# A change to a kernel

A Trainium2 kernel in raw Bass. Each change is traced through the code before it is run; then its result is given, and at the end why.

## The inputs

From the reference program:

~~~python
kernel_name = 'mk_adj_resnorm_d4_adj_256_d4dc5c'
~~~

The reference program's inputs, by name, type and shape:

~~~text
x: float32 [4096, 256]
adj: float32 [4096, 4096]
L0_gnn_Wqkv: float32 [256, 768]
L0_gnn_bqkv: float32 [768]
L0_gnn_Wout: float32 [256, 256]
L0_gnn_bout: float32 [256]
L0_gnn_graph_bias: float32 [1, 1, 1]
L1_gnn_W: float32 [256, 256]
L1_gnn_a: float32 [512]
L2_gnn_W: float32 [256, 256]
L2_gnn_b: float32 [256]
L3_gnn_W: float32 [256, 256]
~~~

## The kernel

This version passes the check below. Parts that the changes do not touch are left out, as marked.

~~~python
from contextlib import ExitStack
import concourse.bass as bass
from concourse import mybir
F32 = mybir.dt.float32
F32R = mybir.dt.float32r
ALU = mybir.AluOpType
ACT = mybir.ActivationFunctionType
AX = mybir.AxisListType
P = 128
N = 4096
D = 256
H = 4
HD = D // H
NT = N // P
DH = D // P
BANK = 512
SCALE = HD ** -0.5
# ... lines 18 to 21 left out
LOWEST = -3.0e38
def wait(eng, sem, value):
    if isinstance(value, int) and value <= 0:
        return
    eng.wait_ge(sem, value)
# ... lines 27 to 35 left out
    def __init__(self, nc, ctx, phase, cleared=None):
        self.nc, self.ctx, self.phase = nc, ctx, phase
        self.cleared = cleared
        self.semaphores = []
    def sb(self, name, shape, dtype=F32):
        return self.ctx.enter_context(self.nc.sbuf_tensor(f"{self.phase}_{name}", shape, dtype))
    def ps(self, name, shape=(P, BANK)):
        return self.ctx.enter_context(self.nc.psum_tensor(f"{self.phase}_{name}", list(shape), F32))
    def sem(self, name):
        if self.cleared:
            return self.cleared.pop()
        made = self.nc.alloc_semaphore(f"{self.phase}_{name}")
        self.semaphores.append(made)
        return made
def tiles_of(dram):
    return dram.rearrange("(k p) d -> p k d", p=P)
# ... lines 52 to 58 left out
        self.tiles = tiles
# ... lines 60 to 70 left out
        self.norm_done = space.sem("ln_norm_done")
    def constants(self, pool):
        pool.memset(self.minus_half[:], -0.5).then_inc(self.half_made, 1)
    def statistics(self, dve, y, turn):
        for t in range(self.tiles):
            dve.bn_stats(self.stats[:, t, :], y[:, t, :]).then_inc(self.stats_done, 1)
        wait_apart(dve, self.stats_done, self.tiles * (turn + 1), self.passed)
        for t in range(self.tiles):
            dve.bn_aggr(self.mean_var[:, t, :], self.stats[:, t, :]).then_inc(self.mean_done, 1)
        dve.wait_ge(self.mean_done, self.tiles * (turn + 1))
        dve.tensor_scalar(self.var_eps[:], self.mean_var[:, :, 1], EPS, None, ALU.add)\
           .then_inc(self.var_done, 1)
    def power(self, pool, turn):
        if isinstance(turn, int) and turn == 0:
            pool.wait_ge(self.half_made, 1)
        pool.wait_ge(self.var_done, turn + 1)
        pool.tensor_tensor(self.rstd[:], self.var_eps[:], self.minus_half[:], ALU.pow)\
            .then_inc(self.rstd_done, 1)
    def normalise(self, dve, y, turn):
        dve.wait_ge(self.rstd_done, turn + 1)
        for t in range(self.tiles):
            dve.tensor_scalar(y[:, t, :], y[:, t, :], self.mean_var[:, t, 0:1], self.rstd[:, t:t + 1],
                              ALU.subtract, ALU.mult).then_inc(self.norm_done, 1)
def layer0_keys_values(nc, x, Wqkv, bqkv, kT, v_heads, value_stored):
    CT = 4
    CN = CT * P
    CHUNKS = N // CN
    x_tiles = tiles_of(x)
    w_rows = tiles_of(Wqkv)
    with ExitStack() as ctx:
        sp = Space(nc, ctx, "kv")
        ident = sp.sb("ident", [P, P])
# ... lines 103 to 109 left out
        turn_bank = [sp.ps(f"turn{i}") for i in range(DH)]
# ... lines 111 to 122 left out
        block = ctx.enter_context(nc.Block())
# ... lines 124 to 150 left out
        def _(pool):
            make_identity(pool, ident, ident_made)
            with pool.Fori(0, CHUNKS // 2) as i:
                for k in range(2):
                    u = 2 * i + k
                    for b in range(2):
                        pool.wait_ge(value_out[b], CT // 2 * (u + 1))
                    for h in range(H):
                        pool.dma_start(v_heads[h, :, bass.ds(u * CT, CT), :],
                                       v_out[:, k, :, h * HD:(h + 1) * HD]).then_inc(value_stored[k], 16)
# ... lines 161 to 194 left out
            def body(i):
                for k in range(2):
                    u = 2 * i + k
                    wait(act, x_turned, DH * u + 1)
                    wait(act, value_made[k], CT * i)
                    act.activation(xT[:, k, 0, :], turn_bank[0][:], ACT.Copy).then_inc(xT_ready[0], 1)
                    for h in range(H):
                        wait(act, key_made, H * u + h + 1)
                        act.activation(kT[:, h, bass.ds(u * CN, CN)], key_bank[h % 2][:], ACT.Identity,
                                       bias=bk[:, h:h + 1]).then_inc(key_hi, 1)
# ... lines 205 to 226 left out
def layer0_attention(nc, x, adj, Wqkv, bqkv, Wout, bout, graph_bias, kT, v_heads, x1, x1_stored):
    CT = 2
    CN = CT * P
    CHUNKS = N // CN
    PIECE = 1024
    PIECES = N // PIECE
    BEATS = CT * PIECES
    GROUP = NT // BEATS
# ... lines 235 to 237 left out
    BP = 512
    BIAS_LOAD = 10
    BIAS_BEATS = (12, 14, 15, 17, 18, 20, 21, 23)
    UNITS = H * CHUNKS
    x_tiles, adj_tiles, x1_tiles, w_rows = tiles_of(x), tiles_of(adj), tiles_of(x1), tiles_of(Wqkv)
    with ExitStack() as ctx:
        sp = Space(nc, ctx, "at")
# ... lines 245 to 256 left out
        ident = sp.sb("ident", [P, P])
# ... lines 258 to 265 left out
        ln = LayerNorm(sp, CT)
        score_bank = sp.ps("score", (P, PIECE))
        turn_bank = [sp.ps(f"turn{i}", (P, GROUP * CN)) for i in range(2)]
# ... lines 269 to 271 left out
        const_loaded = sp.sem("const_loaded")
# ... lines 273 to 292 left out
        projected = sp.sem("projected")
        acc_start = sp.sem("acc_start")
        acc_ready = sp.sem("acc_ready")
        block = ctx.enter_context(nc.Block())
        CONST_LOADS = 2 * DH + 2 + 2 * H + 1 + 1
# ... lines 298 to 354 left out
        def _(pool):
            make_identity(pool, ident, ident_made)
            ln.constants(pool)
            def finish(c):
                ln.power(pool, c)
                pool.wait_ge(ln.norm_done, CT * (c + 1))
                pool.dma_start(x1_tiles[:, bass.ds(c * CT, CT), :], acc[:]).then_inc(x1_stored, 16)
            finish(0)
            with pool.Fori(1, CHUNKS) as c:
                finish(c)
        @block.tensor
        def _(pe):
# ... lines 367 to 417 left out
            def project(s, h):
                pe.wait_ge(oT_ready, s + 1)
                for t in range(CT):
                    last = pe.matmul(mixed_bank[:, t * D:(t + 1) * D], oT[:, t * P:(t + 1) * P], wo[:, h, :],
                                     start=True, stop=True)
                last.then_inc(projected, 1)
# ... lines 424 to 432 left out
            def body(c, last):
                for h, j, at in beats():
                    s = H * c + h
                    before = unit_after(c, h, -1)
                    has_before = not is_first(c, h)
# ... lines 438 to 462 left out
        def _(act):
# ... lines 464 to 474 left out
            def exponentials(c, h, i):
# ... lines 476 to 481 left out
                part = probs[:, k, t, pp * PIECE:(pp + 1) * PIECE]
# ... lines 483 to 497 left out
            def body(c, last):
                for h, j, at in beats():
                    s = H * c + h
                    has_before = not is_first(c, h)
# ... lines 502 to 513 left out
        def _(dve):
# ... lines 515 to 518 left out
            def make_bias(c, i):
                t, pp = piece_at(i)
                dve.wait_ge(adj_loaded[i], 16 * (c + 1))
                for b in range(HALVES):
                    n = HALVES * (BEATS * c + i) + b
                    part = bias[:, t, pp * PIECE + b * BP:pp * PIECE + (b + 1) * BP]
# ... lines 525 to 535 left out
            def read_scores(c, h, i):
# ... lines 537 to 544 left out
                at = slice(pp * PIECE, (pp + 1) * PIECE)
                wait_apart(dve, score_made, BEATS * u + i + 1, passed)
                dve.tensor_tensor_reduce(out=probs[:, k, t, at], in0=score_bank[:], in1=bias[:, t, at],
                                         scale=SCALE, scalar=LOWEST, op0=ALU.add, op1=ALU.max,
# ... lines 549 to 583 left out
            def body(c, last):
                for h, j, at in beats():
                    s = H * c + h
                    before = unit_after(c, h, -1)
                    has_before = not is_first(c, h)
# ... lines 589 to 606 left out
            final = UNITS - 1
# ... lines 608 to 612 left out
def layer1_values(nc, x1, W, a, wh_hi, wh_lo, minus_src, dst_row, cleared):
    CT = 4
    CN = CT * P
    CHUNKS = N // CN
    x_tiles, w_rows = tiles_of(x1), tiles_of(W)
    with ExitStack() as ctx:
        sp = Space(nc, ctx, "wh", cleared)
        ident = sp.sb("ident", [P, P])
# ... lines 621 to 628 left out
        turn_bank = [sp.ps(f"turn{i}") for i in range(DH)]
# ... lines 630 to 637 left out
        hi_ready = sp.sem("hi_ready")
# ... lines 639 to 643 left out
        block = ctx.enter_context(nc.Block())
        @block.sync
        def _(sync):
# ... lines 647 to 659 left out
        def _(pool):
            make_identity(pool, ident, ident_made)
        @block.tensor
        def _(pe):
# ... lines 664 to 692 left out
        def _(act):
            def body(i):
                for k in range(2):
                    u = 2 * i + k
                    wait(act, x_turned, DH * u + 1)
                    wait(act, wh_made[k], CT * i)
                    act.activation(xT[:, k, 0, :], turn_bank[0][:], ACT.Copy).then_inc(xT_ready[0], 1)
                    for t in range(CT):
                        wait(act, wh_made[k], CT * i + t + 1)
                        act.activation(wh_hi[:, bass.ds((u * CT + t) * D, D)], wh_bank[t % 2][:, 0:D], ACT.Copy)\
                           .then_inc(hi_ready, 1)
                    wait(act, row_made, u + 1)
                    act.activation(dst_row[:, bass.ds(u * CN, CN)], row_bank[:], ACT.Copy).then_inc(row_ready, 1)
            first_and_rest(act, CHUNKS // 2, body)
        @block.vector
        def _(dve):
            dve.wait_ge(weights_loaded, 48)
            def body(i):
                for k in range(2):
# ... lines 712 to 717 left out
                    for t in range(CT):
                        wait(dve, hi_ready, CT * u + t + 1)
                        bank = wh_bank[t % 2][:, 0:D]
# ... lines 721 to 726 left out
                        at = bass.ds((u * CT + t) * D, D)
# ... lines 728 to 734 left out
                    for t in range(CT):
                        dve.tensor_copy(dst_wide[:, t, :], dst[:, t:t + 1].to_broadcast([P, P])).then_inc(wide_ready, 1)
            first_and_rest(dve, CHUNKS // 2, body)
class Aggregator:
    CT = 4
    CN = CT * P
    CHUNKS = N // CN
    STEPS = NT
    RING = 4
    LAG = 3
    def __init__(self, space, values_hi, values_lo, ident):
        self.values_hi, self.values_lo, self.ident = values_hi, values_lo, ident
        self.hi = space.sb("hi", [P, self.RING, self.CN], F32R)
        self.lo = space.sb("lo", [P, self.RING, self.CN], F32R)
        self.outT = space.sb("outT", [P, DH, self.CN])
        self.turn_bank = [space.ps(f"turn{i}") for i in range(self.RING)]
        self.out_bank = [space.ps(f"out{i}") for i in range(DH)]
        self.turned = space.sem("turned")
        self.hi_ready = space.sem("hi_ready")
        self.lo_ready = space.sem("lo_ready")
        self.multiplied = space.sem("multiplied")
        self.outT_ready = [space.sem(f"outT_ready{i}") for i in range(DH)]
    def turn(self, pe, c, step, weights):
        g, slot = self.STEPS * c + step, step % self.RING
        wait(pe, self.lo_ready, g - self.RING + 1)
        for t, block in enumerate(weights):
            last = pe.transpose(self.turn_bank[slot][:, t * P:(t + 1) * P], block, self.ident[:])
        last.then_inc(self.turned, 1)
    def multiply(self, pe, c, step, m):
        slot = step % self.RING
        pe.wait_ge(self.lo_ready, self.STEPS * c + step + 1)
        for half in range(DH):
            if step == 0:
                wait(pe, self.outT_ready[half], c)
            at = slice(m * D + half * P, m * D + (half + 1) * P)
            first, final = step == 0, step == self.STEPS - 1
            pe.matmul(self.out_bank[half][:], self.values_hi[:, at], self.hi[:, slot, :], start=first, stop=False)
            pe.matmul(self.out_bank[half][:], self.values_hi[:, at], self.lo[:, slot, :], start=False, stop=False)
            last = pe.matmul(self.out_bank[half][:], self.values_lo[:, at], self.hi[:, slot, :],
                             start=False, stop=final)
        last.then_inc(self.multiplied, 1)
    def read_hi(self, act, c, step):
        g, slot = self.STEPS * c + step, step % self.RING
        act.wait_ge(self.turned, g + 1)
        wait(act, self.multiplied, g - self.RING + 1)
        act.activation(self.hi[:, slot, :], self.turn_bank[slot][:], ACT.Copy).then_inc(self.hi_ready, 1)
    def read_lo(self, dve, c, step):
        g, slot = self.STEPS * c + step, step % self.RING
        dve.wait_ge(self.hi_ready, g + 1)
        dve.tensor_tensor(self.lo[:, slot, :], self.turn_bank[slot][:], self.hi[:, slot, :].bitcast(F32),
                          ALU.subtract).then_inc(self.lo_ready, 1)
    def keep_out(self, eng, copy, half, c, out_used):
        eng.wait_ge(self.multiplied, self.STEPS * (c + 1))
        wait(eng, out_used, c)
        copy(self.outT[:, half, :], self.out_bank[half][:]).then_inc(self.outT_ready[half], 1)
def paired_chunks(eng, body):
    pairs = Aggregator.CHUNKS // 2
    body(0, False)
    with eng.Fori(1, pairs - 1) as i:
        body(i, False)
    body(pairs - 1, True)
def layer1_attention(nc, x1, adj, wh_hi, wh_lo, minus_src, dst_row, inv_deg2, inv_deg3, x2, x2_stored, cleared):
    CT, CN, CHUNKS, STEPS, LAG = Aggregator.CT, Aggregator.CN, Aggregator.CHUNKS, Aggregator.STEPS, Aggregator.LAG
    UNITS = 4
# ... lines 799 to 803 left out
    TURN_SLOTS = ((2, 3, 0, 1), (2, 3, 4, 5))
    LOAD_SLOTS = ((0, 1, 2, 3), (4, 5, 2, 3))
    adj_tiles, x1_tiles, x2_tiles = tiles_of(adj), tiles_of(x1), tiles_of(x2)
    with ExitStack() as ctx:
        sp = Space(nc, ctx, "ga", cleared)
        unit = sp.sb("unit", [P, SLOTS, CT, UC])
        ident = sp.sb("ident", [P, P])
# ... lines 811 to 826 left out
        ag = Aggregator(sp, wh_hi, wh_lo, ident)
        ln = LayerNorm(sp, CT)
# ... lines 829 to 848 left out
        y_loaded = sp.sem("y_loaded")
        out_back = sp.sem("out_back")
        y_ready = sp.sem("y_ready")
        block = ctx.enter_context(nc.Block())
# ... lines 853 to 860 left out
        def mask(eng, c, i, k, n, t, masked, edges, passed, items):
            slot = LOAD_SLOTS[k][n]
            q = quarter(k, slot)
            at = items.index((n, t))
            wait_apart(eng, row_added, ITEMS * c + CT * n + t + 1, passed)
            eng.tensor_scalar(unit[:, slot, t, :], unit[:, slot, t, :], 0.0, NO_EDGE, ALU.is_le, ALU.mult)\
               .then_inc(masked, 1)
            wait_apart(eng, masked, len(items) * c + at + 1, passed)
            corner = k * CN + t * P
            part = unit[:, slot, t, corner:corner + P]
            eng.tensor_tensor(part, part, off_diag[:, bass.ds(q - i + UNITS - 1, 1), :].rearrange("p o m -> p (o m)"),
                              ALU.mult).then_inc(edges, 1)
        @block.sync
        def _(sync):
            def load(i, k, n):
                c = 2 * i + k
                slot = LOAD_SLOTS[k][n]
                if slot in (2, 3):
                    wait_apart(sync, ag.turned, STEPS * (c - 1) + US * (slot - 1), passed_sync)
                else:
                    wait_apart(sync, ag.turned, STEPS * (c - 1), passed_sync)
                q = quarter(k, slot)
                sync.dma_start(unit[:, slot, :, :], adj_tiles[:, bass.ds(c * CT, CT), q * UC:(q + 1) * UC])\
                    .then_inc(adj_loaded[slot], 16)
            for n in range(UNITS):
                load(0, 0, n)
            def body(i, last):
                for k in range(2):
                    c = 2 * i + k
                    nxt = following(i, k)
                    more = not (last and k == 1)
                    if more:
                        for n in range(UNITS - 1):
                            load(*nxt, n)
                    wait(sync, x2_stored, 16 * c)
                    sync.dma_start(y[:], x1_tiles[:, bass.ds(c * CT, CT), :]).then_inc(y_loaded, 16)
                    if more:
                        load(*nxt, UNITS - 1)
# ... lines 899 to 901 left out
        def _(pool):
# ... lines 903 to 907 left out
            pool.tensor_scalar(off_diag[:, UNITS - 1, :], ident[:], -1.0, 1.0, ALU.mult, ALU.add).then_inc(off_made, 1)
            pool.wait_ge(off_made, 2)
            pool.wait_ge(ln.half_made, 1)
            def degrees(c):
                pool.wait_ge(row_steps, 2 * c + 2)
                pool.tensor_tensor(inv_safe[:], row_safe[:], ln.minus_half[:], ALU.pow).then_inc(degree_power, 1)
# ... lines 914 to 922 left out
            def finish(c):
                ln.power(pool, c)
                pool.wait_ge(ln.norm_done, CT * (c + 1))
                pool.dma_start(x2_tiles[:, bass.ds(c * CT, CT), :], y[:]).then_inc(x2_stored, 16)
# ... lines 927 to 929 left out
            def body(i, last):
                for k in range(2):
                    c = 2 * i + k
                    if not (isinstance(c, int) and c == 0):
                        finish(c - 1)
                    if not (last and k == 1):
                        for n in range(UNITS - 1):
                            masks(*following(i, k), n)
                        degrees(c + 1)
# ... lines 939 to 941 left out
        def _(pe):
# ... lines 943 to 945 left out
            def back(c):
                for half in range(DH):
                    pe.wait_ge(ag.outT_ready[half], c + 1)
                wait(pe, y_ready, c)
                for t in range(CT):
                    for half in range(DH):
                        at = t % 2 * D + half * P
# ... lines 953 to 955 left out
            def body(i, last):
                for k in range(2):
                    c = 2 * i + k
                    has_before = not (isinstance(c, int) and c == 0)
                    for step in range(STEPS):
                        n, col = step // US, step % US * P
                        slot = TURN_SLOTS[k][n]
# ... lines 963 to 976 left out
        def _(act):
            def add_rows(i, k, n, t):
                c = 2 * i + k
                slot = LOAD_SLOTS[k][n]
                if t == 0:
                    act.wait_ge(adj_loaded[slot], load_times(k)[slot](i))
                if n == 0 and t == 0:
                    wait(act, row_summed, c)
                part = unit[:, slot, t, :]
                act.activation(part, part, ACT.Copy, accum_out=row_part[:, t, n:n + 1]).then_inc(row_added, 1)
            def exponentials(i, k, n, t):
# ... lines 988 to 992 left out
                part = unit[:, TURN_SLOTS[k][n], t, :]
                act.activation(part, part, ACT.Exp, bias=shift[:, t:t + 1], scale=1.0 - SLOPE,
                               accum_out=sum_part[:, t, n:n + 1]).then_inc(weight_ready, 1)
            def copy(out, in_):
                return act.activation(out, in_, ACT.Copy)
# ... lines 998 to 1002 left out
            def body(i, last):
                for k in range(2):
                    c = 2 * i + k
                    more = not (last and k == 1)
                    has_before = not (isinstance(c, int) and c == 0)
# ... lines 1008 to 1022 left out
            paired_chunks(act, body)
            ag.keep_out(act, copy, 0, CHUNKS - 1, out_back)
        @block.vector
        def _(dve):
            dve.wait_ge(off_made, 2)
            def start_rows(c):
                wait(dve, logit_ready, ITEMS * c)
                dve.tensor_copy(minus_s[:], minus_src[:, bass.ds(c * CT, CT)]).then_inc(minus_s_ready, 1)
            def masks(i, k, n, t):
                mask(dve, 2 * i + k, i, k, n, t, masked_dve, edges_dve, passed_dve, DVE_ITEMS)
            def read_max(i, k, n, t):
                c = 2 * i + k
                slot = LOAD_SLOTS[k][n]
                q = quarter(k, slot)
# ... lines 1037 to 1040 left out
                part = unit[:, slot, t, :]
                dve.tensor_tensor_reduce(out=part, in0=dst_row[:, q * UC:(q + 1) * UC], in1=part, scale=0.25,
                                         scalar=2 * NO_EDGE, op0=ALU.add, op1=ALU.max,
                                         accum_out=max_part[:, t, n:n + 1]).then_inc(max_read, 1)
            def make_shift(c):
# ... lines 1046 to 1049 left out
                dve.scalar_tensor_tensor(out=max_sum[:], in0=max_dst[:], scalar=4.0, in1=minus_s[:],
                                         op0=ALU.mult, op1=ALU.subtract).then_inc(max_steps, 1)
                dve.wait_ge(max_steps, 3 * c + 2)
                dve.scalar_tensor_tensor(out=max_leaky[:], in0=max_sum[:], scalar=SLOPE, in1=max_sum[:],
                                         op0=ALU.mult, op1=ALU.max).then_inc(max_steps, 1)
                dve.wait_ge(max_steps, 3 * c + 3)
                dve.scalar_tensor_tensor(out=shift[:], in0=minus_s[:], scalar=-1.0, in1=max_leaky[:],
                                         op0=ALU.mult, op1=ALU.subtract).then_inc(shift_ready, 1)
            def logits(i, k, n, t):
                slot = TURN_SLOTS[k][n]
                q = quarter(k, slot)
                part = unit[:, slot, t, :]
                dve.scalar_tensor_tensor(out=part, in0=dst_row[:, q * UC:(q + 1) * UC], scalar=minus_s[:, t:t + 1],
                                         in1=part, op0=ALU.max, op1=ALU.add).then_inc(logit_ready, 1)
            def add_row_parts(c):
# ... lines 1065 to 1067 left out
                dve.tensor_reduce(row_sum[:], row_part[:], AX.X, ALU.add).then_inc(row_summed, 1)
# ... lines 1069 to 1071 left out
                dve.tensor_tensor(row_safe[:], row_sum[:], no_row[:], ALU.add).then_inc(row_steps, 1)
            def invert_sums(c):
                dve.wait_ge(weight_ready, ITEMS * (c + 1))
                wait(dve, y_ready, c)
                dve.tensor_reduce(sum_all[:], sum_part[:], AX.X, ALU.add).then_inc(sum_ready, 1)
                dve.wait_ge(sum_ready, c + 1)
                dve.reciprocal(inv_sum[:], sum_all[:]).then_inc(inv_ready, 1)
            def add_out(c):
                dve.wait_ge(out_back, c + 1)
                dve.wait_ge(y_loaded, 16 * (c + 1))
                dve.wait_ge(inv_ready, c + 1)
                for t in range(CT):
                    last = dve.scalar_tensor_tensor(out=y[:, t, :], in0=back_bank[t // 2][:, t % 2 * D:(t % 2 + 1) * D],
                                                    scalar=inv_sum[:, t:t + 1], in1=y[:, t, :],
                                                    op0=ALU.mult, op1=ALU.add)
                last.then_inc(y_ready, 1)
                dve.wait_ge(y_ready, c + 1)
                ln.statistics(dve, y, c)
# ... lines 1090 to 1092 left out
            for n in range(UNITS):
# ... lines 1094 to 1104 left out
            def body(i, last):
                for k in range(2):
                    c = 2 * i + k
                    more = not (last and k == 1)
                    has_before = not (isinstance(c, int) and c == 0)
                    nxt = following(i, k)
                    for step in range(STEPS):
                        ag.read_lo(dve, c, step)
                        if step == 2 and has_before:
                            ag.keep_out(dve, dve.tensor_copy, 1, c - 1, out_back)
# ... lines 1115 to 1117 left out
                                logits(i, k, 1 + item // CT, item % CT)
                        if step == 7 and has_before:
                            add_out(c - 1)
                        if step == 12:
                            if has_before:
                                ln.normalise(dve, y, c - 1)
                            invert_sums(c)
                        if not more:
                            continue
                        if step == 8:
                            start_rows(c + 1)
                        for n, t in MASKS.get(step, ()):
                            masks(*nxt, n, t)
                        for n, t in MAXIMA.get(step, ()):
                            read_max(*nxt, n, t)
                        if step == 27:
                            add_row_parts(c + 1)
                        if step == 30:
                            make_shift(c + 1)
                        if step == 31:
                            for t in range(CT):
                                logits(*nxt, 0, t)
            paired_chunks(dve, body)
            ag.keep_out(dve, dve.tensor_copy, 1, CHUNKS - 1, out_back)
            add_out(CHUNKS - 1)
            ln.normalise(dve, y, CHUNKS - 1)
def clear(nc, semaphores):
    with nc.Block() as block:
        @block.gpsimd
        def _(pool):
            for semaphore in semaphores:
                pool.sem_clear(semaphore)
def scaled_rows(nc, phase, x, inv_deg, rows_hi, rows_lo, cleared=None):
    CT = 4
    CHUNKS = NT // CT
    x_tiles = tiles_of(x)
    with ExitStack() as ctx:
        sp = Space(nc, ctx, phase, cleared)
        xs = sp.sb("xs", [P, 2, CT, D])
        scaled = sp.sb("scaled", [P, 2, CT * D])
        x_loaded = [sp.sem(f"x_loaded{k}") for k in range(2)]
        row_scaled = [sp.sem(f"row_scaled{k}") for k in range(2)]
        hi_ready = sp.sem("hi_ready")
        lo_ready = [sp.sem(f"lo_ready{k}") for k in range(2)]
        block = ctx.enter_context(nc.Block())
        @block.sync
        def _(sync):
            for u in range(CHUNKS):
                k = u % 2
                wait(sync, row_scaled[k], CT * (u // 2))
                sync.dma_start(xs[:, k, :, :], x_tiles[:, u * CT:(u + 1) * CT, :]).then_inc(x_loaded[k], 16)
        @block.scalar
        def _(act):
            for u in range(CHUNKS):
                k = u % 2
                act.wait_ge(row_scaled[k], CT * (u // 2 + 1))
                act.activation(rows_hi[:, u * CT * D:(u + 1) * CT * D], scaled[:, k, :], ACT.Copy).then_inc(hi_ready, 1)
        @block.vector
        def _(dve):
            def split(u):
                k = u % 2
                at = slice(u * CT * D, (u + 1) * CT * D)
                dve.wait_ge(hi_ready, u + 1)
                dve.tensor_tensor(rows_lo[:, at], scaled[:, k, :], rows_hi[:, at].bitcast(F32), ALU.subtract)\
                   .then_inc(lo_ready[k], 1)
            for u in range(CHUNKS):
                k = u % 2
                dve.wait_ge(x_loaded[k], 16 * (u // 2 + 1))
                wait(dve, lo_ready[k], u // 2)
                for t in range(CT):
                    dve.tensor_scalar(scaled[:, k, t * D:(t + 1) * D], xs[:, k, t, :],
                                      inv_deg[:, u * CT + t:u * CT + t + 1], None, ALU.mult).then_inc(row_scaled[k], 1)
# ... lines 1190 to 1208 stand in the diff
        scale = sp.sb("scale", [P, CT])
        ag = Aggregator(sp, rows_hi, rows_lo, ident)
        ln = LayerNorm(sp, CT)
        rows_bank = [sp.ps(f"rows{i}") for i in range(2)]
        ident_made = sp.sem("ident_made")
        const_loaded = sp.sem("const_loaded")
# ... lines 1215 to 1220 stand in the diff
        relu_ready = sp.sem("relu_ready")
# ... lines 1222 to 1237 stand in the diff
                for k in range(2):
# ... lines 1239 to 1249 stand in the diff
            ln.constants(pool)
            def finish(c):
                ln.power(pool, c)
                pool.wait_ge(ln.norm_done, CT * (c + 1))
                pool.dma_start(next_tiles[:, bass.ds(c * CT, CT), :], y[:]).then_inc(next_stored, 16)
            finish(0)
            with pool.Fori(1, CHUNKS) as c:
                finish(c)
        @block.tensor
# ... lines 1259 to 1271 stand in the diff
                wait(pe, y_ready, c)
                for t in range(CT):
                    for half in range(DH):
                        last = pe.matmul(rows_bank[t // 2][:, t % 2 * D:(t % 2 + 1) * D],
                                         ag.outT[:, half, t * P:(t + 1) * P], w[:, half, :],
                                         start=half == 0, stop=half == DH - 1)
                last.then_inc(projected, 1)
            def body(i, last):
                for k in range(2):
                    c = 2 * i + k
                    has_before = not (isinstance(c, int) and c == 0)
                    for step in range(STEPS):
# ... lines 1284 to 1289 stand in the diff
                        elif has_before:
                            ag.multiply(pe, c - 1, STEPS + step - LAG, STEPS + step - LAG)
                        if step == 6 and has_before:
                            project(c - 1)
            paired_chunks(pe, body)
            for step in range(STEPS - LAG, STEPS):
                ag.multiply(pe, CHUNKS - 1, step, step)
            project(CHUNKS - 1)
        @block.scalar
# ... lines 1299 to 1310 stand in the diff
            ag.keep_out(act, copy, 0, CHUNKS - 1, projected)
# ... lines 1312 to 1321 stand in the diff
                dve.tensor_copy(scale[:], inv_deg[:, bass.ds(c * CT, CT)]).then_inc(scale_ready, 1)
# ... lines 1323 to 1334 stand in the diff
                ln.statistics(dve, y, c)
            def body(i, last):
                for k in range(2):
                    c = 2 * i + k
                    has_before = not (isinstance(c, int) and c == 0)
                    for step in range(STEPS):
                        ag.read_lo(dve, c, step)
                        if step == 2 and has_before:
                            ag.keep_out(dve, dve.tensor_copy, 1, c - 1, projected)
                        if step == 9 and has_before:
                            add_rows(c - 1)
                        if step == 13 and has_before:
                            ln.normalise(dve, y, c - 1)
            paired_chunks(dve, body)
# ... lines 1349 to 1362 stand in the diff
        used = layer0_attention(nc, x, adj, Wqkv, bqkv, Wout, bout, graph_bias, kT, v_heads, x1, x1_stored)
    clear(nc, used)
    with ExitStack() as ctx:
        inv_deg2 = ctx.enter_context(nc.sbuf_tensor("inv_deg2", [P, NT], F32))
        inv_deg3 = ctx.enter_context(nc.sbuf_tensor("inv_deg3", [P, NT], F32))
        values_hi = ctx.enter_context(nc.sbuf_tensor("values_hi", [P, NT * D], F32R))
        values_lo = ctx.enter_context(nc.sbuf_tensor("values_lo", [P, NT * D], F32R))
        with ExitStack() as inner:
            minus_src = inner.enter_context(nc.sbuf_tensor("minus_src", [P, NT], F32))
            dst_row = inner.enter_context(nc.sbuf_tensor("dst_row", [P, N], F32))
# ... lines 1373 to 1381 stand in the diff
    import numpy as np
    from concourse import bacc
    from concourse.bass_utils import run_bass_kernel_spmd
    nc = bacc.Bacc("TRN2", target_bir_lowering=False, num_devices=1)
    arrays, args = {}, []
    for name in _INPUTS:
        a = np.ascontiguousarray(inputs[name])
        arrays[f"in_{name}"] = a
        args.append(nc.dram_tensor(f"in_{name}", a.shape, mybir.dt.from_np(a.dtype), kind="ExternalInput").ap())
    out = nc.dram_tensor("out", [N, D], F32, kind="ExternalOutput").ap()
    build(nc, *args, out)
    result = run_bass_kernel_spmd(nc, [arrays], core_ids=[0])
    return result.results[0]["out"]
~~~

## The check

Each version is built for the chip and then run in the instruction-level simulator with its race detector on. The run must end, and the outputs must be finite and agree with the reference within bounds. A version can fail by a data race, a semaphore race, a deadlock, NaN or inf, wrong values, a read of memory that it has not written, or a refusal by the build. The simulator fills memory that was never written with NaN and refuses most reads of bytes that still belong to an earlier tile. The race detector takes semaphore waits and drains, with what follows from them, as order. Queue order serves between TensorE's matmuls and transposes, except in the row-tile case below; on another engine it does not order a compute instruction's write after an earlier compute instruction's read, whatever the distance. It also counts as data races, when nothing orders them, two engines on one PSUM bank and 32-partition quadrant, reads included; two matmuls from different row tiles of one tiling mode into one bank and quadrant; and two Pool instructions in which different Q7 cores both read or both write the same 16 partitions, the cores being counted from each operand's start partition. A wait on an engine's compute instruction covers its earlier compute instructions. Most reads of SBUF or PSUM bytes last written under another tensor's name are refused, padding included.

## Change 1, to the kernel above

~~~diff
--- before.py
+++ after.py
@@ -1190,19 +1190,22 @@
                 if u:
                     split(u - 1)
             split(CHUNKS - 1)
-def graph_convolution(nc, phase, x, adj, W, b, inv_deg, rows_hi, rows_lo, x_next, next_stored, cleared=None):
+def graph_convolution(nc, phase, x, adj, W, b, inv_deg, rows_hi, rows_lo, x_next, next_stored, adjT, adjT_stored):
     CT, CN, CHUNKS, STEPS, LAG = Aggregator.CT, Aggregator.CN, Aggregator.CHUNKS, Aggregator.STEPS, Aggregator.LAG
     UNITS = 4
     UC = N // UNITS
     US = UC // P
+    KEPT = 4
+    SETS = STEPS // KEPT
+    KEEP_SLOTS = 3
     adj_tiles, x_tiles, next_tiles, w_rows = tiles_of(adj), tiles_of(x), tiles_of(x_next), tiles_of(W)
-    linear = b is not None
     with ExitStack() as ctx:
-        sp = Space(nc, ctx, phase, cleared)
+        sp = Space(nc, ctx, phase)
         unit = sp.sb("unit", [P, UNITS, CT, UC])
         ident = sp.sb("ident", [P, P])
+        kept = sp.sb("kept", [P, KEEP_SLOTS, KEPT * CN])
         w_in = sp.sb("w_in", [P, DH, D])
-        w = sp.sb("w", [P, DH, D]) if linear else w_in
+        w = sp.sb("w", [P, DH, D])
         b_rows = sp.sb("b_rows", [P, D])
         y = sp.sb("y", [P, CT, D])
         relu = sp.sb("relu", [P, CT, D])
@@ -1215,6 +1218,7 @@
         w_turned = sp.sem("w_turned")
         w_ready = sp.sem("w_ready")
         adj_loaded = [sp.sem(f"adj_loaded{i}") for i in range(UNITS)]
+        tile_kept = sp.sem("tile_kept")
         y_loaded = sp.sem("y_loaded")
         projected = sp.sem("projected")
         scale_ready = sp.sem("scale_ready")
@@ -1222,16 +1226,19 @@
         bias_added = sp.sem("bias_added")
         y_ready = sp.sem("y_ready")
         block = ctx.enter_context(nc.Block())
-        CONST_LOADS = 1 + linear
+        CONST_LOADS = 2
         @block.sync
         def _(sync):
             def load(c, q):
                 wait(sync, ag.turned, STEPS * (c - 1) + US * (q + 1))
                 sync.dma_start(unit[:, q, :, :], adj_tiles[:, bass.ds(c * CT, CT), q * UC:(q + 1) * UC])\
                     .then_inc(adj_loaded[q], 16)
+            def store(c, n, slot):
+                g = SETS * c + n
+                sync.wait_ge(tile_kept, KEPT * (g + 1))
+                sync.dma_start(adjT[:, bass.ds(g * KEPT * CN, KEPT * CN)], kept[:, slot, :]).then_inc(adjT_stored, 16)
             sync.dma_start(w_in[:], w_rows).then_inc(const_loaded, 16)
-            if linear:
-                sync.dma_start(b_rows[:], b.rearrange("(o d) -> o d", o=1).to_broadcast([P, D])).then_inc(const_loaded, 16)
+            sync.dma_start(b_rows[:], b.rearrange("(o d) -> o d", o=1).to_broadcast([P, D])).then_inc(const_loaded, 16)
             for q in range(UNITS):
                 load(0, q)
             def body(i, last):
@@ -1239,11 +1246,13 @@
                     c = 2 * i + k
                     wait(sync, next_stored, 16 * c)
                     sync.dma_start(y[:], x_tiles[:, bass.ds(c * CT, CT), :]).then_inc(y_loaded, 16)
-                    if not (last and k == 1):
-                        for q in range(UNITS):
-                            load(c + 1, q)
+                    for n in range(SETS):
+                        if not (last and k == 1) and n % 2 == 1:
+                            load(c + 1, n // 2)
+                        store(c, n, n % KEEP_SLOTS)
             paired_chunks(sync, body)
             sync.wait_ge(next_stored, 16 * CHUNKS)
+            sync.wait_ge(adjT_stored, 16 * SETS * CHUNKS)
         @block.gpsimd
         def _(pool):
             make_identity(pool, ident, ident_made)
@@ -1259,13 +1268,12 @@
         def _(pe):
             pe.wait_ge(ident_made, 2)
             pe.wait_ge(const_loaded, 16 * CONST_LOADS)
-            if linear:
-                for half in range(DH):
-                    for out in range(DH):
-                        last = pe.transpose(rows_bank[half][:, out * P:(out + 1) * P],
-                                            w_in[:, out, half * P:(half + 1) * P], ident[:])
-                    last.then_inc(w_turned, 1)
-                pe.wait_ge(w_ready, DH)
+            for half in range(DH):
+                for out in range(DH):
+                    last = pe.transpose(rows_bank[half][:, out * P:(out + 1) * P],
+                                        w_in[:, out, half * P:(half + 1) * P], ident[:])
+                last.then_inc(w_turned, 1)
+            pe.wait_ge(w_ready, DH)
             def project(c):
                 for half in range(DH):
                     pe.wait_ge(ag.outT_ready[half], c + 1)
@@ -1284,6 +1292,7 @@
                         q, col = step // US, step % US * P
                         if step % US == 0:
                             pe.wait_ge(adj_loaded[q], 16 * (c + 1))
+                        wait(pe, tile_kept, STEPS * c + step - ag.RING + 1)
                         ag.turn(pe, c, step, [unit[:, q, t, col:col + P] for t in range(CT)])
                         if step >= LAG:
                             ag.multiply(pe, c, step - LAG, step - LAG)
@@ -1299,12 +1308,19 @@
         def _(act):
             def copy(out, in_):
                 return act.activation(out, in_, ACT.Copy)
+            def keep_tile(c, step):
+                n, part = step // KEPT, step % KEPT
+                if part == 0:
+                    wait(act, adjT_stored, 16 * (SETS * c + n - KEEP_SLOTS + 1))
+                act.activation(kept[:, n % KEEP_SLOTS, part * CN:(part + 1) * CN], ag.turn_bank[step % ag.RING][:], ACT.Copy)\
+                   .then_inc(tile_kept, 1)
             def body(i, last):
                 for k in range(2):
                     c = 2 * i + k
                     has_before = not (isinstance(c, int) and c == 0)
                     for step in range(STEPS):
                         ag.read_hi(act, c, step)
+                        keep_tile(c, step)
                         if step == 2 and has_before:
                             ag.keep_out(act, copy, 0, c - 1, projected)
             paired_chunks(act, body)
@@ -1312,10 +1328,9 @@
         @block.vector
         def _(dve):
             dve.wait_ge(const_loaded, 16 * CONST_LOADS)
-            if linear:
-                for half in range(DH):
-                    dve.wait_ge(w_turned, half + 1)
-                    dve.tensor_copy(w[:, half, :], rows_bank[half][:, 0:D]).then_inc(w_ready, 1)
+            for half in range(DH):
+                dve.wait_ge(w_turned, half + 1)
+                dve.tensor_copy(w[:, half, :], rows_bank[half][:, 0:D]).then_inc(w_ready, 1)
             def add_rows(c):
                 dve.wait_ge(projected, c + 1)
                 dve.wait_ge(y_loaded, 16 * (c + 1))
@@ -1323,12 +1338,8 @@
                 dve.wait_ge(scale_ready, c + 1)
                 for t in range(CT):
                     rows = rows_bank[t // 2][:, t % 2 * D:(t % 2 + 1) * D]
-                    if linear:
-                        dve.scalar_tensor_tensor(out=relu[:, t, :], in0=rows, scalar=scale[:, t:t + 1], in1=b_rows[:],
-                                                 op0=ALU.mult, op1=ALU.add).then_inc(relu_ready, 1)
-                    else:
-                        dve.tensor_scalar(relu[:, t, :], rows, scale[:, t:t + 1], 0.0, ALU.mult, ALU.max)\
-                           .then_inc(relu_ready, 1)
+                    dve.scalar_tensor_tensor(out=relu[:, t, :], in0=rows, scalar=scale[:, t:t + 1], in1=b_rows[:],
+                                             op0=ALU.mult, op1=ALU.add).then_inc(relu_ready, 1)
                 dve.wait_ge(relu_ready, CT * (c + 1))
                 dve.tensor_tensor(y[:], y[:], relu[:], ALU.add).then_inc(y_ready, 1)
                 dve.wait_ge(y_ready, c + 1)
@@ -1349,14 +1360,176 @@
             ag.keep_out(dve, dve.tensor_copy, 1, CHUNKS - 1, projected)
             add_rows(CHUNKS - 1)
             ln.normalise(dve, y, CHUNKS - 1)
+def turned_convolution(nc, phase, x, adjT, W, inv_deg, rows_hi, rows_lo, x_next, next_stored):
+    CT, CN, CHUNKS, STEPS = Aggregator.CT, Aggregator.CN, Aggregator.CHUNKS, Aggregator.STEPS
+    KEPT = 4
+    SETS = STEPS // KEPT
+    PAIR = 2
+    PAIRS = STEPS // PAIR
+    RING = 4
+    x_tiles, next_tiles, w_rows = tiles_of(x), tiles_of(x_next), tiles_of(W)
+    with ExitStack() as ctx:
+        sp = Space(nc, ctx, phase)
+        tiles = sp.sb("tiles", [P, SETS, KEPT * CN])
+        hi = sp.sb("hi", [P, RING, PAIR * CN], F32R)
+        lo = sp.sb("lo", [P, RING, PAIR * CN], F32R)
+        w = sp.sb("w", [P, DH, D])
+        outT = sp.sb("outT", [P, DH, CN])
+        y = sp.sb("y", [P, CT, D])
+        relu = sp.sb("relu", [P, CT, D])
+        scale = sp.sb("scale", [P, CT])
+        ln = LayerNorm(sp, CT)
+        out_bank = [[sp.ps(f"out{k}_{i}") for i in range(DH)] for k in range(2)]
+        rows_bank = [sp.ps(f"rows{i}") for i in range(2)]
+        const_loaded = sp.sem("const_loaded")
+        tiles_loaded = [sp.sem(f"tiles_loaded{n}") for n in range(SETS)]
+        hi_ready = sp.sem("hi_ready")
+        lo_ready = sp.sem("lo_ready")
+        multiplied = sp.sem("multiplied")
+        outT_ready = [sp.sem(f"outT_ready{i}") for i in range(DH)]
+        y_loaded = sp.sem("y_loaded")
+        projected = sp.sem("projected")
+        scale_ready = sp.sem("scale_ready")
+        relu_ready = sp.sem("relu_ready")
+        y_ready = sp.sem("y_ready")
+        block = ctx.enter_context(nc.Block())
+        @block.sync
+        def _(sync):
+            def load(c, n):
+                wait(sync, lo_ready, PAIRS * (c - 1) + (n + 1) * KEPT // PAIR)
+                sync.dma_start(tiles[:, n, :], adjT[:, bass.ds((SETS * c + n) * KEPT * CN, KEPT * CN)])\
+                    .then_inc(tiles_loaded[n], 16)
+            sync.dma_start(w[:], w_rows).then_inc(const_loaded, 16)
+            for n in range(SETS):
+                load(0, n)
+            def body(i, last):
+                for k in range(2):
+                    c = 2 * i + k
+                    wait(sync, next_stored, 16 * c)
+                    sync.dma_start(y[:], x_tiles[:, bass.ds(c * CT, CT), :]).then_inc(y_loaded, 16)
+                    if not (last and k == 1):
+                        for n in range(SETS):
+                            load(c + 1, n)
+            paired_chunks(sync, body)
+            sync.wait_ge(next_stored, 16 * CHUNKS)
+        @block.gpsimd
+        def _(pool):
+            ln.constants(pool)
+            def finish(c):
+                ln.power(pool, c)
+                pool.wait_ge(ln.norm_done, CT * (c + 1))
+                pool.dma_start(next_tiles[:, bass.ds(c * CT, CT), :], y[:]).then_inc(next_stored, 16)
+            finish(0)
+            with pool.Fori(1, CHUNKS) as c:
+                finish(c)
+        @block.tensor
+        def _(pe):
+            pe.wait_ge(const_loaded, 16)
+            def multiply(c, k, pair):
+                slot = pair % RING
+                pe.wait_ge(lo_ready, PAIRS * c + pair + 1)
+                for part in range(PAIR):
+                    m = PAIR * pair + part
+                    block_hi = hi[:, slot, part * CN:(part + 1) * CN]
+                    block_lo = lo[:, slot, part * CN:(part + 1) * CN]
+                    first, final = m == 0, m == STEPS - 1
+                    for half in range(DH):
+                        if first:
+                            wait(pe, outT_ready[half], c - 1)
+                        at = slice(m * D + half * P, m * D + (half + 1) * P)
+                        bank = out_bank[k][half]
+                        pe.matmul(bank[:], rows_hi[:, at], block_hi, start=first, stop=False)
+                        pe.matmul(bank[:], rows_hi[:, at], block_lo, start=False, stop=False)
+                        last = pe.matmul(bank[:], rows_lo[:, at], block_hi, start=False, stop=final)
+                last.then_inc(multiplied, 1)
+            def project(c):
+                for half in range(DH):
+                    pe.wait_ge(outT_ready[half], c + 1)
+                wait(pe, y_ready, c)
+                for t in range(CT):
+                    for half in range(DH):
+                        last = pe.matmul(rows_bank[t // 2][:, t % 2 * D:(t % 2 + 1) * D],
+                                         outT[:, half, t * P:(t + 1) * P], w[:, half, :],
+                                         start=half == 0, stop=half == DH - 1)
+                last.then_inc(projected, 1)
+            def body(i, last):
+                for k in range(2):
+                    c = 2 * i + k
+                    has_before = not (isinstance(c, int) and c == 0)
+                    for pair in range(PAIRS):
+                        multiply(c, k, pair)
+                        if pair == 2 and has_before:
+                            project(c - 1)
+            paired_chunks(pe, body)
+            project(CHUNKS - 1)
+        def keep_out(eng, copy, half, c, k):
+            eng.wait_ge(multiplied, PAIRS * (c + 1))
+            wait(eng, projected, c)
+            copy(outT[:, half, :], out_bank[k][half][:]).then_inc(outT_ready[half], 1)
+        @block.scalar
+        def _(act):
+            def copy(out, in_):
+                return act.activation(out, in_, ACT.Copy)
+            def body(i, last):
+                for k in range(2):
+                    c = 2 * i + k
+                    has_before = not (isinstance(c, int) and c == 0)
+                    for pair in range(PAIRS):
+                        g, n = PAIRS * c + pair, pair * PAIR // KEPT
+                        act.wait_ge(tiles_loaded[n], 16 * (c + 1))
+                        wait(act, multiplied, g - RING + 1)
+                        part = pair * PAIR % KEPT * CN
+                        act.activation(hi[:, pair % RING, :], tiles[:, n, part:part + PAIR * CN], ACT.Copy)\
+                           .then_inc(hi_ready, 1)
+                        if pair == 1 and has_before:
+                            keep_out(act, copy, 0, c - 1, 1 - k)
+            paired_chunks(act, body)
+            keep_out(act, copy, 0, CHUNKS - 1, 1)
+        @block.vector
+        def _(dve):
+            def add_rows(c):
+                dve.wait_ge(projected, c + 1)
+                dve.wait_ge(y_loaded, 16 * (c + 1))
+                dve.tensor_copy(scale[:], inv_deg[:, bass.ds(c * CT, CT)]).then_inc(scale_ready, 1)
+                dve.wait_ge(scale_ready, c + 1)
+                for t in range(CT):
+                    rows = rows_bank[t // 2][:, t % 2 * D:(t % 2 + 1) * D]
+                    dve.tensor_scalar(relu[:, t, :], rows, scale[:, t:t + 1], 0.0, ALU.mult, ALU.max)\
+                       .then_inc(relu_ready, 1)
+                dve.wait_ge(relu_ready, CT * (c + 1))
+                dve.tensor_tensor(y[:], y[:], relu[:], ALU.add).then_inc(y_ready, 1)
+                dve.wait_ge(y_ready, c + 1)
+                ln.statistics(dve, y, c)
+            def body(i, last):
+                for k in range(2):
+                    c = 2 * i + k
+                    has_before = not (isinstance(c, int) and c == 0)
+                    for pair in range(PAIRS):
+                        g, n = PAIRS * c + pair, pair * PAIR // KEPT
+                        dve.wait_ge(hi_ready, g + 1)
+                        part = pair * PAIR % KEPT * CN
+                        dve.tensor_tensor(lo[:, pair % RING, :], tiles[:, n, part:part + PAIR * CN],
+                                          hi[:, pair % RING, :].bitcast(F32), ALU.subtract).then_inc(lo_ready, 1)
+                        if pair == 1 and has_before:
+                            keep_out(dve, dve.tensor_copy, 1, c - 1, 1 - k)
+                        if pair == 5 and has_before:
+                            add_rows(c - 1)
+                        if pair == 7 and has_before:
+                            ln.normalise(dve, y, c - 1)
+            paired_chunks(dve, body)
+            keep_out(dve, dve.tensor_copy, 1, CHUNKS - 1, 1)
+            add_rows(CHUNKS - 1)
+            ln.normalise(dve, y, CHUNKS - 1)
 def build(nc, x, adj, Wqkv, bqkv, Wout, bout, graph_bias, W1, a1, W2, b2, W3, out):
     v_heads = nc.dram_tensor("v_heads", [H, P, NT, HD], F32, kind="Internal").ap()
     x1 = nc.dram_tensor("x1", [N, D], F32, kind="Internal").ap()
     x2 = nc.dram_tensor("x2", [N, D], F32, kind="Internal").ap()
     x3 = nc.dram_tensor("x3", [N, D], F32, kind="Internal").ap()
+    adjT = nc.dram_tensor("adjT", [P, N * N // P], F32, kind="Internal").ap()
     value_stored = [nc.alloc_semaphore(f"value_stored{k}") for k in range(2)]
     x1_stored, x2_stored = nc.alloc_semaphore("x1_stored"), nc.alloc_semaphore("x2_stored")
     x3_stored, out_stored = nc.alloc_semaphore("x3_stored"), nc.alloc_semaphore("out_stored")
+    adjT_stored = nc.alloc_semaphore("adjT_stored")
     with ExitStack() as ctx:
         kT = ctx.enter_context(nc.sbuf_tensor("kT", [P, H, N], F32R))
         layer0_keys_values(nc, x, Wqkv, bqkv, kT, v_heads, value_stored)
@@ -1373,9 +1546,10 @@
             layer1_values(nc, x1, W1, a1, values_hi, values_lo, minus_src, dst_row, used)
             layer1_attention(nc, x1, adj, values_hi, values_lo, minus_src, dst_row, inv_deg2, inv_deg3, x2, x2_stored, used)
         scaled_rows(nc, "s2", x2, inv_deg2, values_hi, values_lo)
-        graph_convolution(nc, "g2", x2, adj, W2, b2, inv_deg2, values_hi, values_lo, x3, x3_stored)
+        graph_convolution(nc, "g2", x2, adj, W2, b2, inv_deg2, values_hi, values_lo, x3, x3_stored,
+                          adjT, adjT_stored)
         scaled_rows(nc, "s3", x3, inv_deg3, values_hi, values_lo)
-        graph_convolution(nc, "g3", x3, adj, W3, None, inv_deg3, values_hi, values_lo, out, out_stored)
+        turned_convolution(nc, "g3", x3, adjT, W3, inv_deg3, values_hi, values_lo, out, out_stored)
 _INPUTS = ["x", "adj", "L0_gnn_Wqkv", "L0_gnn_bqkv", "L0_gnn_Wout", "L0_gnn_bout", "L0_gnn_graph_bias",
            "L1_gnn_W", "L1_gnn_a", "L2_gnn_W", "L2_gnn_b", "L3_gnn_W"]
 def kernel(**inputs):
~~~

### Trace

1. The hunks, in order.
 - The `graph_convolution` signature drops `cleared`, requires `b`, and gains `adjT, adjT_stored`. It adds SBUF `kept` [128, 3, 2048] and gives `w` a separate buffer always.
 - New semaphore `tile_kept`; `CONST_LOADS = 2`.
 - Sync: new `store`; loads are interleaved with stores; final wait on `adjT_stored`.
 - PE: the weight turn is unconditional; there is a new `tile_kept` wait before `ag.turn`.
 - ACT: new `keep_tile`, which reads `turn_bank` and writes `kept`.
 - DVE: the linear form only.
 - New `turned_convolution`: `tiles`, `hi`, `lo`, four out banks, two row banks, eight load semaphores.
 - `build`: DRAM `adjT` [128, 131072], semaphore `adjT_stored`, and g3 calls the new function.

2. Space. In g2, per partition: values 64 KiB, unit 64, kept 24, ident 0.5, w_in and w 4, b_rows 1, y and relu 8, aggregator hi/lo/outT 20. That is about 185.5 KiB plus small tensors, under roughly 208 KiB. In g3: values 64, tiles 64, hi and lo 32, w 2, outT 4, y and relu 8, about 174 KiB. PSUM in g2 is 4 turn + 2 out + 2 rows = 8 banks, and in g3 4 + 2 = 6. Both fit.

3. Weights. With `b` given, `linear` was true before, so g2 keeps the same turn, copy and `w_ready` wait. The two constant loads give 32, and both PE and DVE wait for 32. In g3 `w` is loaded directly, a wait of 16 covers the one load, and ReLU goes through `tensor_scalar` as in the removed branch. This closes.

4. PE reuse of a turn bank. At g = 4 PE waits `lo_ready` >= 1 and `tile_kept` >= 1, so all readers of slot 0 are finished. At g = 36 the values are 33 and 33. Overwriting is ordered.

5. Do the two readers of one turn bank exclude each other? ACT at c = 0, step 0 issues `read_hi`, reading `turn_bank[0]` and giving `hi_ready` = 1. Then `keep_tile(0, 0)` reads `ag.turn_bank[step % ag.RING][:]`, again bank 0, all 128 partitions. Its only wait is `wait(act, adjT_stored, 16 * (SETS * c + n - KEEP_SLOTS + 1))` = 16 * (-2), which is skipped.
 DVE `read_lo` waits `hi_ready` >= 1 and reads `self.turn_bank[slot][:]`, also bank 0, all partitions. Both are released by the completion of `read_hi`. ACT never waits on `lo_ready`, and `read_lo` never waits on `tile_kept`.

6. Could another wait order that pair? PE's joint wait stands after both readers. ACT's next `read_hi` waits `turned` and `multiplied` only, and it also comes after `keep_tile` on the queue. At step 1 the pair is the same on bank 1: `part` = 1 has no wait at all. Nothing orders the pair at any step. The Trainium skill's PSUM page states that two engines on one bank and quadrant collide, reads against reads included, with wrong data for the readers. The check counts this as a data race. It is met at the first tile of g2.

7. Does `kept` reuse hold? Set 3 (step 12) writes slot 0 after `adjT_stored` >= 16. By then stores 0, 1 and 2 may all be in flight on one semaphore. The skill's DMA page warns that engine completions of a later DMA can fill the count while an earlier one is unfinished. So 16 need not mean that store 0 has finished reading. This is a second possible fault, of the semaphore kind, twelve steps later than step 5's pair.

8. Do the queues make progress into chunk 1? In chunk 0, sync has `wait(next_stored, 0)` skipped, loads `y`, then issues stores 0 to 7, interleaved with loads. Load q = 0 waits `turned` >= 8 at n = 1, and store 1 waits `tile_kept` >= 8; both are reached. After chunk 0, `adjT_stored` reaches 128.
 In chunk 1 sync first waits `next_stored` >= 16, before any store of that chunk. That needs `ln.normalise(dve, y, 0)`, which stands after `read_lo(1, 13)`, needing `hi_ready` >= 46.
 ACT must first pass `keep_tile(1, 12)`: n = 3, value 16 * (8 + 3 - 3 + 1) = 144. Only store g = 8 can raise the count from 128 to 144, and it stands behind sync's `next_stored` wait. ACT waits for sync, sync for Pool, Pool for DVE, DVE for ACT. This cycle is certain too, but it closes only in chunk 1, after at least 32 colliding steps of chunk 0.

9. `adjT` layout. Store g covers columns g * 2048 to (g + 1) * 2048, the last being g = 63 and ending at 131072. Load (c, n) uses the same formula, and the final wait is 16 * 64 = 1024, so g3 would read only written bytes. Within a set, tile `part` matches m = 4n + part in g3: pair 3 has n = 1 and part offset 1024, giving m = 6 and 7.

10. g3 rings. The `hi` slot at g = 4 waits `multiplied` >= 1. `lo` is written after `hi_ready` g + 1, which follows the same wait. The load for c + 1, n waits `lo_ready` >= 16c + 2(n + 1), so both readers of that set are finished. Out banks alternate by k: chunk 2 waits `outT_ready` >= 1, which is chunk 0's copy. `outT` reuse waits `projected` >= c. Row banks wait `y_ready` >= c. The accumulation groups lie in separate banks, and PE closes each group before a read through `multiplied`. These close.

11. g3 stall check. Sync in chunk c waits `next_stored` 16c before its loads for c + 1. Normalising c - 1 happens at pair 7 of chunk c, and the tiles of chunk c were requested during chunk c - 1. No cycle forms there.

12. Weighing. The unordered ACT and DVE reads of one turn bank occur on every schedule from the first step of g2. The shared store semaphore follows at step 12, and the four-engine cycle in chunk 1. The forecast is therefore that the race detector objects to the turn bank first, with a hang behind it if the run went on.

Verdict before the run: it fails with a data race (chance of passing: 2 in 100).

### Result

The version failed with a data race.

~~~text
PsumBankConflict: PSUM bank conflict (core 0): DVE READ(g2_turn0) and the earlier Activation READ(g2_turn0) both use PSUM bank 0, partitions 0-31, and nothing orders them: the earlier instruction is Activation instruction #1786 and engine DVE is only synchronized with Activation instructions through #1785.
Prior Instruction I-14703 : ACT Activation out=[dt.float32@g2_kept_set:[[6144, 128], [1, 512]]] in=[dt.float32@g2_turn0_set:[[512, 128], [1, 512]], 0, 1, 0] func=ActivationFunctionType.Copy  update:S[g2_tile_kept]++1
Current Instruction I-15756 : DVE TensorTensor wait:S[g2_hi_ready]>=1 out=[dt.float32r@g2_lo_set:[[2048, 128], [1, 512]]] in=[dt.float32@g2_turn0_set:[[512, 128], [1, 512]], dt.float32@g2_hi_set:[[2048, 128], [1, 512]]] op=AluOpType.subtract  update:S[g2_lo_ready]++1
~~~

## Trying a fix

Steps 5 and 6 found it: Activation #1786 is `keep_tile`'s copy of `g2_turn0`, while the DVE subtract waits only `hi_ready` >= 1, which is #1785, `read_hi`. `keep_tile` must wait for `lo_ready`. The patch also mends steps 7 and 8.

~~~diff
--- before.py
+++ after.py
@@ -1198,5 +1198,5 @@
     KEPT = 4
     SETS = STEPS // KEPT
-    KEEP_SLOTS = 3
+    KEEP_SLOTS = 4
     adj_tiles, x_tiles, next_tiles, w_rows = tiles_of(adj), tiles_of(x), tiles_of(x_next), tiles_of(W)
     with ExitStack() as ctx:
@@ -1237,4 +1237,5 @@
                 g = SETS * c + n
                 sync.wait_ge(tile_kept, KEPT * (g + 1))
+                wait(sync, adjT_stored, 16 * g)
                 sync.dma_start(adjT[:, bass.ds(g * KEPT * CN, KEPT * CN)], kept[:, slot, :]).then_inc(adjT_stored, 16)
             sync.dma_start(w_in[:], w_rows).then_inc(const_loaded, 16)
@@ -1313,4 +1314,5 @@
                 if part == 0:
                     wait(act, adjT_stored, 16 * (SETS * c + n - KEEP_SLOTS + 1))
+                wait(act, ag.lo_ready, STEPS * c + step + 1)
                 act.activation(kept[:, n % KEEP_SLOTS, part * CN:(part + 1) * CN], ag.turn_bank[step % ag.RING][:], ACT.Copy)\
                    .then_inc(tile_kept, 1)
~~~

Each copy follows its `read_lo`. One store in flight makes every count exact. Four slots divide eight sets; with three, set 8 reused slot 0 after six stores, though set 6 held it. Chunk 1 first needs store 8 at step 16, after `normalise` at step 13, so the cycle opens. `kept` grows 8 KiB, to about 194 KiB. Left-out lines and the never-run `turned_convolution` remain the risk. Chance of passing: 87 in 100.

The patched version passed the check.

The pass bears out the missing order between the copy and `read_lo`. It does not test the store wait or the fourth slot alone, nor prove the cycle of step 8 by a run, and the patched version was not run on a chip. The patch cures the fault and keeps the change. It gives up overlap between stores, and later loads on sync queue behind each store's wait. PE's `lo_ready` wait in `turn` is now implied by `tile_kept`.

## Why change 1 failed

The deciding rule is that two engines on one PSUM bank and quadrant need an order, reads included; the check states it, and the Trainium skill's PSUM page says the same of the chip. Before the change the bank had one ACT reader, which `read_lo` followed through `hi_ready`; `turn` overwrote the bank only after `lo_ready`. On a chip the two reads become ready almost together, so an overlap with wrong data is likely (not run).

The trace in hindsight. Step 5 decided it, and step 6 excluded every other order. Step 5 is false in "Both are released by the completion of `read_hi`": only DVE waits on `hi_ready`; the keep copy has no wait at step 0 and merely follows on ACT's queue. Step 10's "The accumulation groups lie in separate banks" holds for the out banks only: in g3's `project`, tiles t = 0 and 1 share `rows_bank[0]`, and 2 and 3 share `rows_bank[1]`. That is harmless, because each group is closed before the next one in its bank starts.

Steps 7 and 8 named further faults, neither of them shown by a run. By the code, step 8's cycle stands: 144 is needed and 128 reached. With four slots `keep_tile(1, 12)` needs 16 * (8 + 3 - 4 + 1) = 128, which chunk 0's eight stores supply.

Step 7 stopped at set 3. With three slots the order of slots also breaks at a chunk's edge, where set 8 takes slot 0 two sets after set 6, as the forecast of the try says. In the patched version each store waits for all earlier ones, so an increment that ACT's wait did not count is ordered after those it counted.

To carry over. When a change adds a second read of a PSUM bank on one engine, check that every other engine's read of that bank in the same 32-partition quadrant is ordered against the new read, in either direction: one reader waits, directly or through other waits, for an increment of the other read or of a later compute instruction or drain on the other's engine. A wait on the earlier read's semaphore, or a wait by the later writer, does not separate the readers.
